# Transformer layer with modulated windowed attention and routed mixture of experts

A Trainium2 kernel in Tile, and a series of changes to it. Each change is traced through the code, then its result is given.

The kernel first loads activations and weights with DMAs from the sync queue and computes the modulation vectors and gates from `c_in`. A software pipeline over eight batches then runs QKV projection, transposes, soft-capped windowed attention, output projection and expert routing, with matmuls and transposes on TensorE, `Tanh` and `Exp` on ScalarE, and most elementwise work on VectorE and GpSimd. Its tiles come from the SBUF pools `wk` and `prob` and the PSUM pools `ps_m`, `ps_s` and `ps_o`, while `keep` holds per-batch results for the second half. After those pools close, a loop over 16 token blocks and 18 experts computes the up products, transposes them in groups and accumulates the down products in `ps_y`. Semaphores derived from the tile accesses order the engines, and a tile's first write waits for every access of the earlier tile in its slot.

## The inputs

The reference program's inputs, by name, type and shape:

~~~text
L0_attn_hidden_states: float32 [8, 256, 256]
L0_attn_Wq: float32 [256, 256]
L0_attn_Wk: float32 [64, 256]
L0_attn_Wv: float32 [64, 256]
L0_attn_Wo: float32 [256, 256]
L0_ffn_gate_w: float32 [16, 256]
L0_ffn_expert_bias: float32 [16]
L0_ffn_w1: float32 [16, 256, 176]
L0_ffn_w2: float32 [16, 176, 256]
L0_ffn_w3: float32 [16, 256, 176]
L0_ffn_sw1: float32 [256, 352]
L0_ffn_sw2: float32 [352, 256]
L0_ffn_sw3: float32 [256, 352]
L0_c: float32 [8, 256]
L0_wmod: float32 [256, 1536]
~~~

## The kernel

This version passes the check below.

~~~python
import math
from contextlib import ExitStack
import concourse.bass as bass
import concourse.tile as tile
from concourse import mybir
from concourse.masks import make_identity
from concourse._compat import with_exitstack
F32 = mybir.dt.float32
AF = mybir.ActivationFunctionType
ALU = mybir.AluOpType
AX = mybir.AxisListType
PSUM = bass.MemoryType.PSUM
P = 128
B, S, HID = 8, 256, 256
NT = S // P
NK = HID // P
H, KV, D = 8, 2, 32
REP = H // KV
NH = H + 2 * KV
SW = 64
SCALAR = 256.0
QK_EPS = 1e-6
LN_EPS = 1e-5
SOFTCAP = 30.0
E, INTER, NSH = 16, 176, 2
TOPK, G, TOPK_G = 4, 4, 2
EG = E // G
NE = E + NSH
FF = NE * INTER
NFC = (FF + P - 1) // P
GRP = 4
NGRP = (NFC + GRP - 1) // GRP
@with_exitstack
def kernel_body(
    ctx: ExitStack,
    tc: tile.TileContext,
    x_in: bass.AP,
    wqkvT: bass.AP,
    woT: bass.AP,
    gate_wT: bass.AP,
    expert_bias: bass.AP,
    w1: bass.AP,
    w2: bass.AP,
    w3: bass.AP,
    sw1: bass.AP,
    sw2: bass.AP,
    sw3: bass.AP,
    c_in: bass.AP,
    wmod: bass.AP,
    rope: bass.AP,
    out: bass.AP,
):
    nc = tc.nc
    const = ctx.enter_context(tc.tile_pool(name="const", bufs=1))
    keep = ctx.enter_context(tc.tile_pool(name="keep", bufs=B))
    c_sb = const.tile([B, HID], F32)
    nc.sync.dma_start(out=c_sb, in_=c_in)
    xs = []
    for b in range(B):
        xs.append(keep.tile([P, NT, HID], F32, tag="x", name=f"x_{b}"))
    def load_x(b):
        nc.sync.dma_start(out=xs[b], in_=x_in[b].rearrange("(t p) d -> p t d", p=P))
    load_x(0)
    mctx = ctx.enter_context(ExitStack())
    mp = mctx.enter_context(tc.tile_pool(name="modw", bufs=1))
    mps = mctx.enter_context(tc.tile_pool(name="modps", bufs=2, space=PSUM))
    wmod_sb = mp.tile([P, NK, 6 * HID], F32)
    nc.sync.dma_start(out=wmod_sb, in_=wmod.rearrange("(k p) n -> p k n", p=P))
    wqkv_sb = const.tile([P, NK, NH * D], F32)
    nc.sync.dma_start(out=wqkv_sb, in_=wqkvT.rearrange("(k p) n -> p k n", p=P))
    rope_sb = const.tile([P, NT, 2, D], F32)
    nc.sync.dma_start(out=rope_sb, in_=rope.rearrange("(t p) a d -> p t a d", p=P))
    load_x(1)
    wo_sb = const.tile([P, NK, HID], F32)
    nc.sync.dma_start(out=wo_sb, in_=woT.rearrange("(k p) n -> p k n", p=P))
    gw_sb = const.tile([P, NK, E], F32)
    nc.sync.dma_start(out=gw_sb, in_=gate_wT.rearrange("(k p) n -> p k n", p=P))
    bias_sb = const.tile([P, E], F32)
    nc.sync.dma_start(
        out=bias_sb,
        in_=expert_bias.rearrange("(o e) -> o e", o=1).to_broadcast([P, E]),
    )
    for b in range(2, B):
        load_x(b)
    w13_sb = const.tile([P, NK, NE, 2 * INTER], F32)
    w2_sb = const.tile([P, NFC, HID], F32)
    for e0 in range(0, E, EG):
        for half, w in enumerate((w1, w3)):
            for k in range(NK):
                nc.sync.dma_start(
                    out=w13_sb[:, k, e0 : e0 + EG, half * INTER : (half + 1) * INTER],
                    in_=w[e0 : e0 + EG, k * P : (k + 1) * P, :].rearrange("e p h -> p e h"),
                )
    for half, w in enumerate((sw1, sw3)):
        for k in range(NK):
            nc.sync.dma_start(
                out=w13_sb[:, k, E:NE, half * INTER : (half + 1) * INTER],
                in_=w[k * P : (k + 1) * P, :].rearrange("p (s h) -> p s h", s=NSH),
            )
    n_routed = E * INTER // P
    n_shared = NSH * INTER // P
    tail = NSH * INTER - n_shared * P
    w2_rows = w2.rearrange("e h d -> (e h) d")
    for c0 in range(0, n_routed, n_routed // 2):
        c1 = c0 + n_routed // 2
        nc.sync.dma_start(
            out=w2_sb[:, c0:c1, :],
            in_=w2_rows[c0 * P : c1 * P, :].rearrange("(c p) d -> p c d", p=P),
        )
    nc.sync.dma_start(
        out=w2_sb[:, n_routed : n_routed + n_shared, :],
        in_=sw2[0 : n_shared * P, :].rearrange("(c p) d -> p c d", p=P),
    )
    nc.sync.dma_start(out=w2_sb[:tail, NFC - 1, :], in_=sw2[n_shared * P :, :])
    ident = const.tile([P, P], F32)
    make_identity(nc, ident)
    nhalf = const.tile([P, NT * NH], F32)
    nc.gpsimd.memset(nhalf, -0.5)
    cap = const.tile([P, S + P], F32)
    nc.gpsimd.memset(cap, 1.0)
    nc.gpsimd.affine_select(
        out=cap[:, 0:S], in_=cap[:, 0:S], compare_op=ALU.is_ge, fill=-1.0,
        base=0, pattern=[[1, S]], channel_multiplier=-1,
    )
    nc.gpsimd.affine_select(
        out=cap[:, 0:S], in_=cap[:, 0:S], compare_op=ALU.is_ge, fill=-1.0,
        base=SW - 1, pattern=[[-1, S]], channel_multiplier=1,
    )
    nc.gpsimd.tensor_copy(cap[:, S : S + P], cap[:, 0:P])
    pmask = const.tile([P, P], F32)
    nc.gpsimd.memset(pmask, -1.0)
    nc.scalar.activation(pmask, pmask, AF.Exp, scale=SOFTCAP)
    lowG = const.tile([P, G, G], F32)
    lowE = const.tile([P, E, E], F32)
    for low, n in ((lowG, G), (lowE, E)):
        nc.gpsimd.memset(low, 1.0)
        nc.gpsimd.affine_select(
            out=low, in_=low, compare_op=ALU.is_gt, fill=0.0,
            base=0, pattern=[[1, n], [-1, n]], channel_multiplier=0,
        )
    pick = const.tile([B, B, P], F32)
    nc.vector.tensor_copy(pick, ident[0:B, 0:B].unsqueeze(2).to_broadcast([B, B, P]))
    gates = const.tile([B, 2, HID], F32)
    modT = const.tile([P, 4, NK, B], F32)
    mod_sb = mp.tile([B, 6, HID], F32)
    sig = mp.tile([B, HID], F32)
    nc.scalar.activation(sig, c_sb, AF.Exp, scale=-1.0)
    nc.vector.tensor_scalar(sig, sig, 1.0, None, ALU.add)
    nc.vector.reciprocal(sig, sig)
    sc = mp.tile([B, HID], F32)
    nc.vector.tensor_tensor(sc, c_sb, sig, ALU.mult)
    pt = mps.tile([P, NK, B], F32, tag="pt", name="scT_ps")
    for k in range(NK):
        nc.tensor.transpose(pt[:, k, :], sc[:, k * P : (k + 1) * P], ident[:B, :B])
    scT = mp.tile([P, NK, B], F32)
    nc.vector.tensor_copy(scT, pt)
    mod_flat = mod_sb.rearrange("p a d -> p (a d)")
    for n in range(3):
        pm = mps.tile([B, 512], F32, tag="pm", name=f"mod_ps_{n}")
        for k in range(NK):
            nc.tensor.matmul(
                out=pm,
                lhsT=scT[:, k, :],
                rhs=wmod_sb[:, k, n * 512 : (n + 1) * 512],
                start=(k == 0),
                stop=(k == NK - 1),
            )
        nc.vector.tensor_copy(mod_flat[:, n * 512 : (n + 1) * 512], pm)
    for a in (1, 4):
        nc.vector.tensor_scalar(mod_sb[:, a, :], mod_sb[:, a, :], 1.0, None, ALU.add)
    pt2 = mps.tile([P, 4, NK, B], F32, tag="pt", name="modT_ps")
    for i, a in enumerate((0, 1, 3, 4)):
        for k in range(NK):
            nc.tensor.transpose(
                pt2[:, i, k, :], mod_sb[:, a, k * P : (k + 1) * P], ident[:B, :B]
            )
    nc.vector.tensor_copy(modT, pt2)
    for i, a in enumerate((2, 5)):
        g = mod_sb[:, a, :]
        sgn = mp.tile([B, HID], F32, tag="sgn", name=f"sgn_{i}")
        nc.vector.tensor_scalar(sgn, g, 0.0, 2.0, ALU.is_ge, ALU.mult)
        mag = mp.tile([B, HID], F32, tag="mag", name=f"mag_{i}")
        nc.vector.scalar_tensor_tensor(mag, g, -1.0, g, ALU.mult, ALU.max)
        nc.vector.tensor_scalar(mag, mag, 0.25, None, ALU.max)
        nc.vector.scalar_tensor_tensor(gates[:, i, :], sgn, -1.0, mag, ALU.add, ALU.mult)
    mctx.close()
    gbs, h2Ts, cws = [], [], []
    with ExitStack() as actx:
        wk = actx.enter_context(tc.tile_pool(name="wk", bufs=2))
        prob = actx.enter_context(tc.tile_pool(name="prob", bufs=3))
        ps_m = actx.enter_context(tc.tile_pool(name="ps_m", bufs=2, space=PSUM))
        ps_s = actx.enter_context(tc.tile_pool(name="ps_s", bufs=2, space=PSUM))
        ps_o = actx.enter_context(tc.tile_pool(name="ps_o", bufs=2, space=PSUM))
        def misc(name):
            return ps_m.tile([P, 512], F32, tag="mm", name=name)
        def layernorm(src, name):
            st = wk.tile([P, NT, 6], F32, tag="ln_st", name=f"st_{name}")
            mv = wk.tile([P, NT, 2], F32, tag="ln_mv", name=f"mv_{name}")
            for t in range(NT):
                nc.vector.bn_stats(st[:, t, :], src[:, t, :])
                nc.vector.bn_aggr(mv[:, t, :], st[:, t, :])
            rs = wk.tile([P, NT, 1], F32, tag="ln_rs", name=f"rs_{name}")
            nc.vector.tensor_scalar(rs, mv[:, :, 1:2], LN_EPS, None, ALU.add)
            nc.gpsimd.tensor_tensor(rs[:, :, 0], rs[:, :, 0], nhalf[:, 0:NT], ALU.pow)
            xn = wk.tile([P, NT, HID], F32, tag="xn", name=f"xn_{name}")
            for t in range(NT):
                nc.vector.tensor_scalar(
                    xn[:, t, :], src[:, t, :], mv[:, t, 0:1], rs[:, t, :],
                    ALU.subtract, ALU.mult,
                )
            return xn
        def transposed(src, name):
            pt = misc(f"pt_{name}").rearrange("p (k s) -> p k s", k=NK)
            for k in range(NK):
                for t in range(NT):
                    nc.tensor.transpose(
                        pt[:, k, t * P : (t + 1) * P], src[:, t, k * P : (k + 1) * P], ident
                    )
            return pt
        def modulate(dst, pt, i, b):
            nc.vector.tensor_scalar(
                dst[:, 0, :], pt[:, 0, :], modT[:, i + 1, 0, b : b + 1],
                modT[:, i, 0, b : b + 1], ALU.mult, ALU.add,
            )
            nc.scalar.activation(
                dst[:, 1, :], pt[:, 1, :], AF.Identity,
                bias=modT[:, i, 1, b : b + 1], scale=modT[:, i + 1, 1, b : b + 1],
            )
        st1, st2, st3 = {}, {}, {}
        def qkv_stage(b):
            xn = layernorm(xs[b], f"a{b}")
            pt = transposed(xn, f"a{b}")
            hT = wk.tile([P, NK, S], F32, tag="hT", name=f"hT_{b}")
            modulate(hT, pt, 0, b)
            raw = wk.tile([P, NT, H + KV, D], F32, tag="raw", name=f"raw_{b}")
            r = wk.tile([P, NT, NH, D], F32, tag="r", name=f"r_{b}")
            for t in range(NT):
                pq = misc(f"pq_{b}_{t}")
                for k in range(NK):
                    nc.tensor.matmul(
                        out=pq[:, 0 : NH * D],
                        lhsT=hT[:, k, t * P : (t + 1) * P],
                        rhs=wqkv_sb[:, k, :],
                        start=(k == 0),
                        stop=(k == NK - 1),
                    )
                pqh = pq[:, 0 : NH * D].rearrange("p (h d) -> p h d", d=D)
                nc.scalar.copy(raw[:, t], pqh[:, 0 : H + KV, :])
                nc.scalar.copy(r[:, t, H + KV : NH, :], pqh[:, H + KV : NH, :])
            rot = wk.tile([P, NT, H + KV, D], F32, tag="scr", name=f"rot_{b}")
            hd = D // 2
            for t in range(NT):
                shape = [P, H + KV, D]
                nc.gpsimd.tensor_tensor(
                    r[:, t, 0 : H + KV, :], raw[:, t],
                    rope_sb[:, t, 0, :].unsqueeze(1).to_broadcast(shape), ALU.mult,
                )
            for lo, hi in ((0, hd), (hd, 0)):
                nc.vector.tensor_tensor(
                    rot[:, :, :, lo : lo + hd], raw[:, :, :, hi : hi + hd],
                    rope_sb[:, :, 1, lo : lo + hd].unsqueeze(2)
                    .to_broadcast([P, NT, H + KV, hd]),
                    ALU.mult,
                )
            nc.vector.tensor_tensor(
                r[:, :, 0 : H + KV, :], r[:, :, 0 : H + KV, :], rot, ALU.add
            )
            rf = r.rearrange("p t h d -> p (t h) d")
            n = NT * NH
            mean = wk.tile([P, n], F32, tag="mean", name=f"mean_{b}")
            nc.vector.tensor_reduce(mean, rf, AX.X, ALU.add)
            nc.vector.tensor_scalar(mean, mean, 1.0 / D, None, ALU.mult)
            nc.vector.tensor_tensor(
                rf, rf, mean.unsqueeze(2).to_broadcast([P, n, D]), ALU.subtract
            )
            sq = wk.tile([P, n, D], F32, tag="scr", name=f"sq_{b}")
            nc.scalar.activation(sq, rf, AF.Square)
            rstd = wk.tile([P, NT, NH], F32, tag="rstd", name=f"rstd_{b}")
            rstdf = rstd.rearrange("p t h -> p (t h)")
            nc.vector.tensor_reduce(rstdf, sq, AX.X, ALU.add)
            nc.vector.tensor_scalar(rstdf, rstdf, 1.0 / D, QK_EPS, ALU.mult, ALU.add)
            nc.gpsimd.tensor_tensor(rstdf, rstdf, nhalf, ALU.pow)
            qn = wk.tile([P, NT, H, D], F32, tag="qn", name=f"qn_{b}")
            nc.vector.tensor_tensor(
                qn, r[:, :, 0:H, :],
                rstd[:, :, 0:H].unsqueeze(3).to_broadcast([P, NT, H, D]), ALU.mult,
            )
            kn = wk.tile([P, NT, KV, REP, D], F32, tag="kn", name=f"kn_{b}")
            for t in range(NT):
                shape = [P, KV, REP, D]
                nc.gpsimd.tensor_tensor(
                    kn[:, t],
                    r[:, t, H : H + KV, :].unsqueeze(2).to_broadcast(shape),
                    rstd[:, t, H : H + KV].unsqueeze(2).unsqueeze(3).to_broadcast(shape),
                    ALU.mult,
                )
            va = wk.tile([P, NT, KV, D + 1], F32, tag="va", name=f"va_{b}", bufs=3)
            nc.gpsimd.memset(va[:, :, :, D : D + 1], 1.0)
            nc.vector.tensor_tensor(
                va[:, :, :, 0:D], r[:, :, H + KV : NH, :],
                rstd[:, :, H + KV : NH].unsqueeze(3).to_broadcast([P, NT, KV, D]), ALU.mult,
            )
            st1[b] = (qn, kn, va)
        def qk_transpose_stage(b):
            qn, kn, va = st1.pop(b)
            qT = wk.tile([P, NK, S], F32, tag="qT", name=f"qT_{b}")
            kT = wk.tile([P, KV, S], F32, tag="kT", name=f"kT_{b}")
            pt = transposed(qn.rearrange("p t h d -> p t (h d)"), f"q{b}")
            nc.scalar.copy(qT, pt)
            pt = transposed(kn.rearrange("p t g r d -> p t (g r d)"), f"k{b}")
            nc.vector.tensor_copy(kT, pt)
            st2[b] = (qT, kT, va)
        def attention_stage(b):
            qT, kT, va = st2.pop(b)
            at = wk.tile([P, NT, H, D], F32, tag="at", name=f"at_{b}")
            scale = SCALAR / math.sqrt(D) / SOFTCAP
            probs, outs = {}, {}
            def scores(pr):
                c = 2 * pr // REP
                ps = ps_s.tile([P, 2, 512], F32, tag="sc", name=f"sc_{b}_{pr}")
                for j in range(2):
                    r0 = ((2 * pr + j) % REP) * D
                    rows = slice(r0, r0 + D)
                    nc.tensor.matmul(
                        out=ps[:, j, 0:S], lhsT=kT[rows, c, 0:P], rhs=qT[rows, c, :],
                        start=True, stop=True,
                    )
                    nc.tensor.matmul(
                        out=ps[:, j, S : S + P], lhsT=kT[rows, c, P:S], rhs=qT[rows, c, P:S],
                        start=True, stop=True,
                    )
                th = prob.tile([P, 2, S + P], F32, tag="th", name=f"th_{b}_{pr}")
                nc.scalar.activation(th, ps[:, :, 0 : S + P], AF.Tanh, scale=scale)
                nc.vector.tensor_tensor(
                    th, th, cap.unsqueeze(1).to_broadcast([P, 2, S + P]), ALU.min
                )
                nc.scalar.activation(th, th, AF.Exp, scale=SOFTCAP)
                probs[pr] = th
            def values(pr):
                pe = probs.pop(pr)
                c = 2 * pr // REP
                if c not in outs:
                    outs[c] = ps_o.tile([P, NT, REP, 64], F32, tag="o", name=f"o_{b}_{c}")
                po = outs[c]
                for j in range(2):
                    i = (2 * pr + j) % REP
                    for t, blocks in enumerate(
                        (
                            (pe[:, j, 0:P], pmask),
                            (pe[:, j, P:S], pe[:, j, S : S + P]),
                        )
                    ):
                        for kb, lhsT in enumerate(blocks):
                            nc.tensor.matmul(
                                out=po[:, t, i, 0 : D + 1], lhsT=lhsT, rhs=va[:, kb, c, :],
                                start=(kb == 0), stop=(kb == NT - 1),
                            )
                if (2 * pr + 2) % REP == 0:
                    rec = wk.tile([P, NT, REP], F32, tag="rec", name=f"rec_{b}_{c}")
                    nc.vector.reciprocal(rec, po[:, :, :, D])
                    nc.vector.tensor_tensor(
                        at[:, :, c * REP : (c + 1) * REP, :], po[:, :, :, 0:D],
                        rec.unsqueeze(3).to_broadcast([P, NT, REP, D]), ALU.mult,
                    )
            npr = H // 2
            for pr in range(npr + 1):
                if pr < npr:
                    scores(pr)
                if pr >= 1:
                    values(pr - 1)
            st3[b] = at
        def project_stage(b):
            at = st3.pop(b)
            pg = misc(f"pg_{b}")
            nc.tensor.matmul(
                out=pg, lhsT=pick[:, b, :], rhs=gates.rearrange("p a d -> p (a d)"),
                start=True, stop=True,
            )
            ga = wk.tile([P, HID], F32, tag="ga", name=f"ga_{b}")
            gb = keep.tile([P, HID], F32, tag="gb", name=f"gb_{b}")
            nc.scalar.copy(ga, pg[:, 0:HID])
            nc.scalar.copy(gb, pg[:, HID : 2 * HID])
            pt = transposed(at.rearrange("p t h d -> p t (h d)"), f"o{b}")
            aT = wk.tile([P, NK, S], F32, tag="aT", name=f"aT_{b}")
            nc.scalar.copy(aT, pt)
            pw = misc(f"pw_{b}").rearrange("p (t d) -> p t d", t=NT)
            for t in range(NT):
                for k in range(NK):
                    nc.tensor.matmul(
                        out=pw[:, t, :], lhsT=aT[:, k, t * P : (t + 1) * P], rhs=wo_sb[:, k, :],
                        start=(k == 0), stop=(k == NK - 1),
                    )
            ao = wk.tile([P, NT, HID], F32, tag="ao", name=f"ao_{b}")
            nc.vector.tensor_tensor(
                ao, pw, ga.unsqueeze(1).to_broadcast([P, NT, HID]), ALU.mult
            )
            nc.gpsimd.tensor_tensor(xs[b], xs[b], ao, ALU.add)
            gbs.append(gb)
            st3[b] = layernorm(xs[b], f"f{b}")
        def route_stage(b):
            pt = transposed(st3.pop(b), f"f{b}")
            h2T = keep.tile([P, NK, S], F32, tag="h2T", name=f"h2T_{b}")
            modulate(h2T, pt, 2, b)
            h2Ts.append(h2T)
            pr = misc(f"pr_{b}")[:, 0 : NT * E].rearrange("p (t e) -> p t e", t=NT)
            for t in range(NT):
                for k in range(NK):
                    nc.tensor.matmul(
                        out=pr[:, t, :], lhsT=h2T[:, k, t * P : (t + 1) * P], rhs=gw_sb[:, k, :],
                        start=(k == 0), stop=(k == NK - 1),
                    )
            def small(shape, tag, bufs=2):
                return wk.tile(shape, F32, tag=tag, name=f"{tag}_{b}", bufs=bufs)
            sg = small([P, NT, E], "sg")
            nc.scalar.activation(sg, pr, AF.Exp, scale=-1.0)
            nc.vector.tensor_scalar(sg, sg, 1.0, None, ALU.add)
            nc.vector.reciprocal(sg, sg)
            sb = small([P, NT, E], "sb")
            nc.vector.tensor_tensor(
                sb, sg, bias_sb.unsqueeze(1).to_broadcast([P, NT, E]), ALU.add
            )
            gs = small([P, NT, G], "gs")
            nc.vector.tensor_reduce(
                gs, sb.rearrange("p t (g e) -> p t g e", g=G), AX.X, ALU.max
            )
            def beaten(v, n, low, tag):
                shape = [P, NT, n, n]
                mine = v.unsqueeze(3).to_broadcast(shape)
                other = v.unsqueeze(2).to_broadcast(shape)
                gt = small(shape, f"gt{tag}", 1)
                nc.vector.tensor_tensor(gt, other, mine, ALU.is_gt)
                eq = small(shape, f"eq{tag}", 1)
                nc.vector.tensor_tensor(eq, other, mine, ALU.is_equal)
                for t in range(NT):
                    nc.gpsimd.tensor_tensor(eq[:, t], eq[:, t], low, ALU.mult)
                nc.vector.tensor_tensor(gt, gt, eq, ALU.add)
                return gt
            gtg = beaten(gs, G, lowG, "g")
            rg = small([P, NT, G], "rg")
            nc.vector.tensor_reduce(rg, gtg, AX.X, ALU.add)
            gm = small([P, NT, G, EG], "gm")
            nc.vector.tensor_scalar(
                gm, rg.unsqueeze(3).to_broadcast([P, NT, G, EG]), float(TOPK_G), None, ALU.is_lt
            )
            gmf = gm.rearrange("p t g e -> p t (g e)")
            gte = beaten(sb, E, lowE, "e")
            nc.vector.tensor_tensor(
                gte, gte, gmf.unsqueeze(2).to_broadcast([P, NT, E, E]), ALU.mult
            )
            re = small([P, NT, E], "re")
            nc.vector.tensor_reduce(re, gte, AX.X, ALU.add)
            nc.vector.scalar_tensor_tensor(re, re, float(TOPK), gmf, ALU.is_lt, ALU.mult)
            nc.vector.tensor_tensor(re, re, sg, ALU.mult)
            ws = small([P, NT], "ws")
            nc.vector.tensor_reduce(ws, re, AX.X, ALU.add)
            nc.vector.reciprocal(ws, ws)
            cw = keep.tile([P, NT, NE], F32, tag="cw", name=f"cw_{b}")
            nc.gpsimd.memset(cw[:, :, E:NE], 1.0)
            nc.vector.tensor_tensor(
                cw[:, :, 0:E], re, ws.unsqueeze(2).to_broadcast([P, NT, E]), ALU.mult
            )
            cws.append(cw)
        for s in range(B + 2):
            if 0 <= s - 1 < B:
                qk_transpose_stage(s - 1)
            if s < B:
                qkv_stage(s)
            if 0 <= s - 2 < B:
                project_stage(s - 2)
            if 0 <= s - 1 < B:
                attention_stage(s - 1)
            if 0 <= s - 2 < B:
                route_stage(s - 2)
    hp = ctx.enter_context(tc.tile_pool(name="hp", bufs=2))
    sp = ctx.enter_context(tc.tile_pool(name="sp", bufs=3))
    ps_u = ctx.enter_context(tc.tile_pool(name="ps_u", bufs=3, space=PSUM))
    ps_t = ctx.enter_context(tc.tile_pool(name="ps_t", bufs=2, space=PSUM))
    ps_y = ctx.enter_context(tc.tile_pool(name="ps_y", bufs=2, space=PSUM))
    hs, hTs, ys = {}, {}, {}
    def up(u, e):
        b, t = divmod(u, NT)
        if e == 0:
            hs[u] = hp.tile([P, FF], F32, tag="h", name=f"h_{u}")
        pu = ps_u.tile([P, 512], F32, tag="u", name=f"u_{u}_{e}")
        for k in range(NK):
            nc.tensor.matmul(
                out=pu[:, 0 : 2 * INTER],
                lhsT=h2Ts[b][:, k, t * P : (t + 1) * P],
                rhs=w13_sb[:, k, e, :],
                start=(k == 0), stop=(k == NK - 1),
            )
        si = sp.tile([P, INTER], F32, tag="si", name=f"si_{u}_{e}")
        nc.scalar.activation(si, pu[:, 0:INTER], AF.Silu)
        nc.vector.scalar_tensor_tensor(
            hs[u][:, e * INTER : (e + 1) * INTER], si, cws[b][:, t, e : e + 1],
            pu[:, INTER : 2 * INTER], ALU.mult, ALU.mult,
        )
    def chunks(g):
        return [(i, c, min(P, FF - c * P)) for i, c in enumerate(range(g * GRP, min(NFC, (g + 1) * GRP)))]
    def turn(u, g):
        pt = ps_t.tile([P, GRP, P], F32, tag="t", name=f"t_{u}_{g}")
        hT = sp.tile([P, GRP, P], F32, tag="ht", name=f"ht_{u}_{g}")
        for i, c, n in chunks(g):
            nc.tensor.transpose(pt[:n, i, :], hs[u][:, c * P : c * P + n], ident)
        last = chunks(g)
        n = last[0][2]
        dst, src = hT[:n, 0 : len(last), :], pt[:n, 0 : len(last), :]
        if g % 2 == 0:
            nc.vector.tensor_copy(dst, src)
        else:
            nc.scalar.copy(dst, src)
        hTs[u, g] = hT
    def down(u, g):
        b, t = divmod(u, NT)
        if g == 0:
            ys[u] = ps_y.tile([P, 512], F32, tag="y", name=f"y_{u}")
        y = ys[u]
        hT = hTs.pop((u, g))
        for i, c, n in chunks(g):
            nc.tensor.matmul(
                out=y[:, 0:HID], lhsT=hT[:n, i, :], rhs=w2_sb[:n, c, :],
                start=(c == 0), stop=(c == NFC - 1),
            )
        if g == NGRP - 1:
            o = sp.tile([P, HID], F32, tag="o", name=f"out_{u}")
            nc.vector.tensor_tensor(o, y[:, 0:HID], gbs[b], ALU.mult)
            nc.gpsimd.tensor_tensor(o, o, xs[b][:, t, :], ALU.add)
            nc.sync.dma_start(out=out[b, t * P : (t + 1) * P, :], in_=o)
    todo = {}
    nu = B * NT
    for u in range(nu):
        for g in range(NGRP):
            done = u * NE + (min(FF, (g + 1) * GRP * P) - 1) // INTER
            todo.setdefault(done + 2, []).append((turn, u, g))
            todo.setdefault(done + 3, []).append((down, u, g))
    for i in range(nu * NE + 4):
        if i < nu * NE:
            up(*divmod(i, NE))
        for f, u, g in todo.pop(i, ()):
            f(u, g)
    assert not todo
def _rope_tables(np):
    inv = np.float32(1.0) / np.power(
        np.float32(1000000.0), np.arange(0, D, 2, dtype=np.float32) / np.float32(D)
    ).astype(np.float32)
    freqs = np.arange(S, dtype=np.float32)[:, None] * inv[None, :]
    cos, sin = np.cos(freqs), np.sin(freqs)
    return np.stack(
        [np.concatenate([cos, cos], -1), np.concatenate([-sin, sin], -1)], axis=1
    ).astype(np.float32)
def kernel(**inputs):
    import numpy as _np
    import concourse.bacc as _bacc
    import concourse.tile as _tile
    from concourse import mybir as _mybir
    from concourse.bass_utils import run_bass_kernel_spmd as _run
    a = {k: _np.asarray(v) for k, v in inputs.items()}
    feeds = [
        ("x", a["L0_attn_hidden_states"]),
        (
            "wqkvT",
            _np.concatenate([a["L0_attn_Wq"], a["L0_attn_Wk"], a["L0_attn_Wv"]], axis=0).T,
        ),
        ("woT", a["L0_attn_Wo"].T),
        ("gate_wT", a["L0_ffn_gate_w"].T),
        ("expert_bias", a["L0_ffn_expert_bias"]),
        ("w1", a["L0_ffn_w1"]),
        ("w2", a["L0_ffn_w2"]),
        ("w3", a["L0_ffn_w3"]),
        ("sw1", a["L0_ffn_sw1"]),
        ("sw2", a["L0_ffn_sw2"]),
        ("sw3", a["L0_ffn_sw3"]),
        ("c", a["L0_c"]),
        ("wmod", a["L0_wmod"]),
        ("rope", _rope_tables(_np)),
    ]
    nc = _bacc.Bacc("TRN2", target_bir_lowering=False, num_devices=1)
    arrays, args = {}, []
    for name, v in feeds:
        v = _np.ascontiguousarray(v)
        arrays[f"in_{name}_dram"] = v
        args.append(
            nc.dram_tensor(
                f"in_{name}_dram", v.shape, _mybir.dt.from_np(v.dtype), kind="ExternalInput"
            ).ap()
        )
    args.append(nc.dram_tensor("out_0_dram", (B, S, HID), F32, kind="ExternalOutput").ap())
    with _tile.TileContext(nc) as tc:
        kernel_body(tc, *args)
    r = _run(nc, [arrays], core_ids=[0])
    return r.results[0]["out_0_dram"]
~~~

## The check

Each version is built for the chip and then run in the instruction-level simulator with its race detector on. The run must end, and the outputs must be finite and agree with the reference within bounds. A version can fail by a data race (a PSUM bank conflict among them), a semaphore race, a deadlock, NaN or inf, wrong values, a read of memory that it has not written, or a refusal by the build. The simulator fills memory that was never written with NaN and refuses most reads of bytes that still belong to an earlier tile. Tile gives a tile its slot at its first write; tiles of one tag take their slots in the order in which the code first writes them, while other ready work may be reordered; a deadlock over slots is found when the kernel is built.

## Change 1, to the kernel above

~~~diff
--- before.py
+++ after.py
@@ -188,9 +188,9 @@
     with ExitStack() as actx:
         wk = actx.enter_context(tc.tile_pool(name="wk", bufs=2))
         prob = actx.enter_context(tc.tile_pool(name="prob", bufs=3))
-        ps_m = actx.enter_context(tc.tile_pool(name="ps_m", bufs=2, space=PSUM))
+        ps_m = actx.enter_context(tc.tile_pool(name="ps_m", bufs=3, space=PSUM))
         ps_s = actx.enter_context(tc.tile_pool(name="ps_s", bufs=2, space=PSUM))
-        ps_o = actx.enter_context(tc.tile_pool(name="ps_o", bufs=2, space=PSUM))
+        ps_o = actx.enter_context(tc.tile_pool(name="ps_o", bufs=1, space=PSUM))
         def misc(name):
             return ps_m.tile([P, 512], F32, tag="mm", name=name)
         def layernorm(src, name):
~~~

The change gives `ps_m` a third buffer and leaves `ps_o` with one, while `ps_s` stays at two. Two things are to be checked: whether the first write of each `o` tile in `values` waits until `rec` and `at` have been computed from the previous one, and whether `ps_m`, `ps_s` and `ps_o` together fit the eight PSUM banks.

Since `c = 2 * pr // REP`, `values(0)` and `values(1)` fill the first `o` tile of a batch, and `values(2)` and `values(3)` the second. At `pr` 1 and 3 VectorE reads the tile twice, in `nc.vector.reciprocal(rec, po[:, :, :, D])` and in the product into `at`. These are its only readers, and both stand in the code ahead of the first matmul into the next `o` tile, so with one slot that matmul waits for both. The reads need the tile's own matmuls, one of two `rec` slots and an `at` slot. `at_{b}` takes the slot of batch `b - 2`, whose last reader, `project_stage(b - 2)`, is called one step earlier. No read waits for the later `o` tile, so the wait ends.

An `mm` tile of 512 fp32 fills one 2 KiB bank, and three slots take 3. An `sc` tile of 2 × 512 fp32 takes two banks, and two slots take 4. The `o` tile has 2 × 4 × 64 = 512 fp32, one bank. The sum is 8, and `mctx.close()` has already given back the banks of `modps`.

Verdict: it passes the check.

Result: the version passed the check.

## Change 2, to the kernel above

~~~diff
--- before.py
+++ after.py
@@ -229,9 +229,11 @@
         st1, st2, st3 = {}, {}, {}
         def qkv_stage(b):
             xn = layernorm(xs[b], f"a{b}")
+            yield
             pt = transposed(xn, f"a{b}")
             hT = wk.tile([P, NK, S], F32, tag="hT", name=f"hT_{b}")
             modulate(hT, pt, 0, b)
+            yield
             raw = wk.tile([P, NT, H + KV, D], F32, tag="raw", name=f"raw_{b}")
             r = wk.tile([P, NT, NH, D], F32, tag="r", name=f"r_{b}")
             for t in range(NT):
@@ -247,6 +249,7 @@
                 pqh = pq[:, 0 : NH * D].rearrange("p (h d) -> p h d", d=D)
                 nc.scalar.copy(raw[:, t], pqh[:, 0 : H + KV, :])
                 nc.scalar.copy(r[:, t, H + KV : NH, :], pqh[:, H + KV : NH, :])
+            yield
             rot = wk.tile([P, NT, H + KV, D], F32, tag="scr", name=f"rot_{b}")
             hd = D // 2
             for t in range(NT):
@@ -265,6 +268,7 @@
             nc.vector.tensor_tensor(
                 r[:, :, 0 : H + KV, :], r[:, :, 0 : H + KV, :], rot, ALU.add
             )
+            yield
             rf = r.rearrange("p t h d -> p (t h) d")
             n = NT * NH
             mean = wk.tile([P, n], F32, tag="mean", name=f"mean_{b}")
@@ -273,6 +277,7 @@
             nc.vector.tensor_tensor(
                 rf, rf, mean.unsqueeze(2).to_broadcast([P, n, D]), ALU.subtract
             )
+            yield
             sq = wk.tile([P, n, D], F32, tag="scr", name=f"sq_{b}")
             nc.scalar.activation(sq, rf, AF.Square)
             rstd = wk.tile([P, NT, NH], F32, tag="rstd", name=f"rstd_{b}")
@@ -280,6 +285,7 @@
             nc.vector.tensor_reduce(rstdf, sq, AX.X, ALU.add)
             nc.vector.tensor_scalar(rstdf, rstdf, 1.0 / D, QK_EPS, ALU.mult, ALU.add)
             nc.gpsimd.tensor_tensor(rstdf, rstdf, nhalf, ALU.pow)
+            yield
             qn = wk.tile([P, NT, H, D], F32, tag="qn", name=f"qn_{b}")
             nc.vector.tensor_tensor(
                 qn, r[:, :, 0:H, :],
@@ -366,10 +372,12 @@
             for pr in range(npr + 1):
                 if pr < npr:
                     scores(pr)
+                    yield
                 if pr >= 1:
                     values(pr - 1)
+                    yield
             st3[b] = at
-        def project_stage(b):
+        def project_and_route_stage(b):
             at = st3.pop(b)
             pg = misc(f"pg_{b}")
             nc.tensor.matmul(
@@ -380,9 +388,11 @@
             gb = keep.tile([P, HID], F32, tag="gb", name=f"gb_{b}")
             nc.scalar.copy(ga, pg[:, 0:HID])
             nc.scalar.copy(gb, pg[:, HID : 2 * HID])
+            yield
             pt = transposed(at.rearrange("p t h d -> p t (h d)"), f"o{b}")
             aT = wk.tile([P, NK, S], F32, tag="aT", name=f"aT_{b}")
             nc.scalar.copy(aT, pt)
+            yield
             pw = misc(f"pw_{b}").rearrange("p (t d) -> p t d", t=NT)
             for t in range(NT):
                 for k in range(NK):
@@ -396,9 +406,10 @@
             )
             nc.gpsimd.tensor_tensor(xs[b], xs[b], ao, ALU.add)
             gbs.append(gb)
-            st3[b] = layernorm(xs[b], f"f{b}")
-        def route_stage(b):
-            pt = transposed(st3.pop(b), f"f{b}")
+            yield
+            xn = layernorm(xs[b], f"f{b}")
+            yield
+            pt = transposed(xn, f"f{b}")
             h2T = keep.tile([P, NK, S], F32, tag="h2T", name=f"h2T_{b}")
             modulate(h2T, pt, 2, b)
             h2Ts.append(h2T)
@@ -415,6 +426,7 @@
             nc.scalar.activation(sg, pr, AF.Exp, scale=-1.0)
             nc.vector.tensor_scalar(sg, sg, 1.0, None, ALU.add)
             nc.vector.reciprocal(sg, sg)
+            yield
             sb = small([P, NT, E], "sb")
             nc.vector.tensor_tensor(
                 sb, sg, bias_sb.unsqueeze(1).to_broadcast([P, NT, E]), ALU.add
@@ -435,6 +447,7 @@
                     nc.gpsimd.tensor_tensor(eq[:, t], eq[:, t], low, ALU.mult)
                 nc.vector.tensor_tensor(gt, gt, eq, ALU.add)
                 return gt
+            yield
             gtg = beaten(gs, G, lowG, "g")
             rg = small([P, NT, G], "rg")
             nc.vector.tensor_reduce(rg, gtg, AX.X, ALU.add)
@@ -443,6 +456,7 @@
                 gm, rg.unsqueeze(3).to_broadcast([P, NT, G, EG]), float(TOPK_G), None, ALU.is_lt
             )
             gmf = gm.rearrange("p t g e -> p t (g e)")
+            yield
             gte = beaten(sb, E, lowE, "e")
             nc.vector.tensor_tensor(
                 gte, gte, gmf.unsqueeze(2).to_broadcast([P, NT, E, E]), ALU.mult
@@ -463,14 +477,17 @@
         for s in range(B + 2):
             if 0 <= s - 1 < B:
                 qk_transpose_stage(s - 1)
+            running = []
+            if 0 <= s - 1 < B:
+                running.append(attention_stage(s - 1))
             if s < B:
-                qkv_stage(s)
+                running.append(qkv_stage(s))
             if 0 <= s - 2 < B:
-                project_stage(s - 2)
-            if 0 <= s - 1 < B:
-                attention_stage(s - 1)
-            if 0 <= s - 2 < B:
-                route_stage(s - 2)
+                running.append(project_and_route_stage(s - 2))
+            while running:
+                for stage in list(running):
+                    if next(stage, running) is running:
+                        running.remove(stage)
     hp = ctx.enter_context(tc.tile_pool(name="hp", bufs=2))
     sp = ctx.enter_context(tc.tile_pool(name="sp", bufs=3))
     ps_u = ctx.enter_context(tc.tile_pool(name="ps_u", bufs=3, space=PSUM))
~~~

The change turns the attention, QKV and merged project-and-route stages into generators and advances those of one step in round-robin. Two things are to be checked: whether the interleaved first writes to shared tags such as `mm`, `xn` and `ln_st` always find a slot whose earlier readers can finish, and whether each entry of `st1`, `st2` and `st3` is set before the stage that pops it runs.

Each `mm` tile of the generators is written and read between two neighbouring `yield` lines: `pt` up to `modulate`, `pq` up to its copies, `pg` up to `gb`, the `o` transpose up to `aT`, `pw` up to `ao`, and `pr` up to `Exp`; the two of `qk_transpose_stage` are written and read within its plain call. Every earlier `mm` reader therefore precedes the next `mm` write. The `ln_st`, `ln_mv` and `ln_rs` tiles live inside one `layernorm` call. `xn_a` is written in round 1 and read in round 2; `xn_f` is written in round 4 and read in round 5. A `th` tile takes its slot from three tiles back, whose `values` call has already been made. Code order itself satisfies every slot wait, so no circle forms.

`while running` exhausts all generators before the next step. `st1[s]` is set at the end of `qkv_stage(s)` and popped at the start of step `s + 1`. `st2[s - 1]` is set by the plain call `qk_transpose_stage(s - 1)` before the attention generator's first `next` pops it. `st3[b]` is set as attention ends, and the merged stage pops it one step later.

Verdict: it passes the check.

Result: the version passed the check.

## Change 3, on top of change 1

~~~diff
--- before.py
+++ after.py
@@ -188,8 +188,8 @@
     with ExitStack() as actx:
         wk = actx.enter_context(tc.tile_pool(name="wk", bufs=2))
         prob = actx.enter_context(tc.tile_pool(name="prob", bufs=3))
-        ps_m = actx.enter_context(tc.tile_pool(name="ps_m", bufs=3, space=PSUM))
-        ps_s = actx.enter_context(tc.tile_pool(name="ps_s", bufs=2, space=PSUM))
+        ps_m = actx.enter_context(tc.tile_pool(name="ps_m", bufs=4, space=PSUM))
+        ps_s = actx.enter_context(tc.tile_pool(name="ps_s", bufs=1, space=PSUM))
         ps_o = actx.enter_context(tc.tile_pool(name="ps_o", bufs=1, space=PSUM))
         def misc(name):
             return ps_m.tile([P, 512], F32, tag="mm", name=name)
@@ -390,7 +390,7 @@
                         out=pw[:, t, :], lhsT=aT[:, k, t * P : (t + 1) * P], rhs=wo_sb[:, k, :],
                         start=(k == 0), stop=(k == NK - 1),
                     )
-            ao = wk.tile([P, NT, HID], F32, tag="ao", name=f"ao_{b}")
+            ao = wk.tile([P, NT, HID], F32, tag="ao", name=f"ao_{b}", bufs=1)
             nc.vector.tensor_tensor(
                 ao, pw, ga.unsqueeze(1).to_broadcast([P, NT, HID]), ALU.mult
             )
~~~

The change gives `ps_m` a fourth buffer and leaves one each for `ps_s` and the `ao` tag. Two things are to be checked: whether `scores` can refill the single `sc` tile without a circular wait on the `Tanh` activation or on `values`, and whether each write of `ao` follows the GpSimd addition into `xs[b]` that reads the previous one.

`scores(pr)` writes `sc` with four matmuls, and its `Tanh` is the tile's only reader. The single slot makes the next `scores` matmul wait for that `Tanh`. `Tanh` writes `th`, which has three slots, so it needs the tile three back to be free. Within a batch that tile's last reader is `values(pr - 3)`, called two iterations earlier; for `pr` 0 to 2 it belongs to the preceding batch. `values` in turn needs its own `th`, `va` and the single `o` slot, which is freed by the `rec` and `at` instructions printed before the next `o` write. Every wait points to an earlier call, so no circle closes. The banks are 4 for `mm`, 2 for `sc` and 1 for `o`, seven of eight.

VectorE writes `ao` once per `project_stage`, and `nc.gpsimd.tensor_tensor(xs[b], xs[b], ao, ALU.add)` is the only reader. With one slot the write for batch `b` waits for the addition of batch `b - 1`. That addition needs its own `ao` and the earlier accesses of `xs[b - 1]`, all ahead of it in the code, so it completes and frees the slot.

Verdict: it passes the check.

Result: the version passed the check.

## Change 4, to the kernel above

~~~diff
--- before.py
+++ after.py
@@ -22,6 +22,7 @@
 QK_EPS = 1e-6
 LN_EPS = 1e-5
 SOFTCAP = 30.0
+SIG_MIN = -87.0
 E, INTER, NSH = 16, 176, 2
 TOPK, G, TOPK_G = 4, 4, 2
 EG = E // G
@@ -190,7 +191,7 @@
         prob = actx.enter_context(tc.tile_pool(name="prob", bufs=3))
         ps_m = actx.enter_context(tc.tile_pool(name="ps_m", bufs=2, space=PSUM))
         ps_s = actx.enter_context(tc.tile_pool(name="ps_s", bufs=2, space=PSUM))
-        ps_o = actx.enter_context(tc.tile_pool(name="ps_o", bufs=2, space=PSUM))
+        ps_o = actx.enter_context(tc.tile_pool(name="ps_o", bufs=1, space=PSUM))
         def misc(name):
             return ps_m.tile([P, 512], F32, tag="mm", name=name)
         def layernorm(src, name):
@@ -314,7 +315,7 @@
             qT, kT, va = st2.pop(b)
             at = wk.tile([P, NT, H, D], F32, tag="at", name=f"at_{b}")
             scale = SCALAR / math.sqrt(D) / SOFTCAP
-            probs, outs = {}, {}
+            probs, sums = {}, {}
             def scores(pr):
                 c = 2 * pr // REP
                 ps = ps_s.tile([P, 2, 512], F32, tag="sc", name=f"sc_{b}_{pr}")
@@ -339,35 +340,45 @@
             def values(pr):
                 pe = probs.pop(pr)
                 c = 2 * pr // REP
-                if c not in outs:
-                    outs[c] = ps_o.tile([P, NT, REP, 64], F32, tag="o", name=f"o_{b}_{c}")
-                po = outs[c]
-                for j in range(2):
-                    i = (2 * pr + j) % REP
-                    for t, blocks in enumerate(
-                        (
-                            (pe[:, j, 0:P], pmask),
-                            (pe[:, j, P:S], pe[:, j, S : S + P]),
+                pv = ps_o.tile([D + 1, 2, S], F32, tag="pv", name=f"pv_{b}_{pr}")
+                nc.tensor.matmul(
+                    out=pv, lhsT=va[:, 0, c, :], rhs=pe[:, :, 0:S], start=True, stop=False
+                )
+                nc.tensor.matmul(
+                    out=pv[:, :, P:S], lhsT=va[:, 1, c, :], rhs=pe[:, :, S : S + P],
+                    start=False, stop=False,
+                )
+                nc.tensor.matmul(
+                    out=pv[:, :, 0:P], lhsT=va[:, 1, c, :],
+                    rhs=pmask.unsqueeze(1).to_broadcast([P, 2, P]),
+                    start=False, stop=True,
+                )
+                vs = prob.tile([D + 1, 2, S], F32, tag="vs", name=f"vs_{b}_{pr}", bufs=2)
+                nc.scalar.copy(vs, pv)
+                sums[pr] = vs
+            def normalise(pr):
+                vs = sums.pop(pr)
+                po = ps_o.tile([P, NT, 2, 64], F32, tag="po", name=f"po_{b}_{pr}")
+                for t in range(NT):
+                    for j in range(2):
+                        nc.tensor.transpose(
+                            po[:, t, j, 0 : D + 1], vs[:, j, t * P : (t + 1) * P],
+                            ident[: D + 1, : D + 1],
                         )
-                    ):
-                        for kb, lhsT in enumerate(blocks):
-                            nc.tensor.matmul(
-                                out=po[:, t, i, 0 : D + 1], lhsT=lhsT, rhs=va[:, kb, c, :],
-                                start=(kb == 0), stop=(kb == NT - 1),
-                            )
-                if (2 * pr + 2) % REP == 0:
-                    rec = wk.tile([P, NT, REP], F32, tag="rec", name=f"rec_{b}_{c}")
-                    nc.vector.reciprocal(rec, po[:, :, :, D])
-                    nc.vector.tensor_tensor(
-                        at[:, :, c * REP : (c + 1) * REP, :], po[:, :, :, 0:D],
-                        rec.unsqueeze(3).to_broadcast([P, NT, REP, D]), ALU.mult,
-                    )
+                rec = wk.tile([P, NT, 2], F32, tag="rec", name=f"rec_{b}_{pr}")
+                nc.vector.reciprocal(rec, po[:, :, :, D])
+                nc.vector.tensor_tensor(
+                    at[:, :, 2 * pr : 2 * pr + 2, :], po[:, :, :, 0:D],
+                    rec.unsqueeze(3).to_broadcast([P, NT, 2, D]), ALU.mult,
+                )
             npr = H // 2
-            for pr in range(npr + 1):
+            for pr in range(npr + 2):
                 if pr < npr:
                     scores(pr)
-                if pr >= 1:
+                if 0 <= pr - 1 < npr:
                     values(pr - 1)
+                if pr >= 2:
+                    normalise(pr - 2)
             st3[b] = at
         def project_stage(b):
             at = st3.pop(b)
@@ -390,7 +401,7 @@
                         out=pw[:, t, :], lhsT=aT[:, k, t * P : (t + 1) * P], rhs=wo_sb[:, k, :],
                         start=(k == 0), stop=(k == NK - 1),
                     )
-            ao = wk.tile([P, NT, HID], F32, tag="ao", name=f"ao_{b}")
+            ao = wk.tile([P, NT, HID], F32, tag="ao", name=f"ao_{b}", bufs=1)
             nc.vector.tensor_tensor(
                 ao, pw, ga.unsqueeze(1).to_broadcast([P, NT, HID]), ALU.mult
             )
@@ -412,7 +423,8 @@
             def small(shape, tag, bufs=2):
                 return wk.tile(shape, F32, tag=tag, name=f"{tag}_{b}", bufs=bufs)
             sg = small([P, NT, E], "sg")
-            nc.scalar.activation(sg, pr, AF.Exp, scale=-1.0)
+            nc.vector.tensor_scalar(sg, pr, SIG_MIN, None, ALU.max)
+            nc.scalar.activation(sg, sg, AF.Exp, scale=-1.0)
             nc.vector.tensor_scalar(sg, sg, 1.0, None, ALU.add)
             nc.vector.reciprocal(sg, sg)
             sb = small([P, NT, E], "sb")
~~~

The change computes the value product transposed into `pv`, transposes it back in a new `normalise` step, clamps the router logits and cuts buffers of `ps_o` and `ao`. Two things are to be checked: whether the three matmuls into `pv` accumulate the right key blocks under their start flags, and whether the `pv` and `po` tags fit PSUM beside `ps_m` and `ps_s`.

`pe[:, :, 0:S]` holds keys 0–127 for all 256 queries, `pe[:, :, S : S + P]` keys 128–255 for queries 128–255, and `pmask` keys 128–255 for queries 0–127. `pv` has 2 × 256 fp32, one bank. The matmul with `start=True` writes all 512 columns on 33 partitions. The Trainium skill, page "PSUM — Partial Sum Buffer", says that such a matmul clears the written bits and sets those it writes, and that one without the flag adds where bits are set. The second matmul thus adds into `pv[:, :, P:S]` and the third into `pv[:, :, 0:P]`, so every query receives both key blocks.

`mm` takes 2 banks, `sc` 4, `pv` and `po` one each: eight. The copy to `vs` frees `pv`, two VectorE reads free `po`, and `normalise(pr - 2)` frees a `vs` slot before `values(pr)`.

In SBUF, `const`, `keep` and `wk` take 93,280 + 42,240 + 62,176 bytes of about 208 KiB. About 15,296 are left, and `prob` needs 3 × 3,072 + 2 × 2,048 = 13,312. The clamp keeps `Exp` at or below e^87, finite in fp32.

Verdict: it passes the check.

Result: the version passed the check.

## Change 5, on top of change 4

~~~diff
--- before.py
+++ after.py
@@ -22,7 +22,6 @@
 QK_EPS = 1e-6
 LN_EPS = 1e-5
 SOFTCAP = 30.0
-SIG_MIN = -87.0
 E, INTER, NSH = 16, 176, 2
 TOPK, G, TOPK_G = 4, 4, 2
 EG = E // G
@@ -189,8 +188,8 @@
     with ExitStack() as actx:
         wk = actx.enter_context(tc.tile_pool(name="wk", bufs=2))
         prob = actx.enter_context(tc.tile_pool(name="prob", bufs=3))
-        ps_m = actx.enter_context(tc.tile_pool(name="ps_m", bufs=2, space=PSUM))
-        ps_s = actx.enter_context(tc.tile_pool(name="ps_s", bufs=2, space=PSUM))
+        ps_m = actx.enter_context(tc.tile_pool(name="ps_m", bufs=4, space=PSUM))
+        ps_s = actx.enter_context(tc.tile_pool(name="ps_s", bufs=1, space=PSUM))
         ps_o = actx.enter_context(tc.tile_pool(name="ps_o", bufs=1, space=PSUM))
         def misc(name):
             return ps_m.tile([P, 512], F32, tag="mm", name=name)
@@ -423,8 +422,7 @@
             def small(shape, tag, bufs=2):
                 return wk.tile(shape, F32, tag=tag, name=f"{tag}_{b}", bufs=bufs)
             sg = small([P, NT, E], "sg")
-            nc.vector.tensor_scalar(sg, pr, SIG_MIN, None, ALU.max)
-            nc.scalar.activation(sg, sg, AF.Exp, scale=-1.0)
+            nc.scalar.activation(sg, pr, AF.Exp, scale=-1.0)
             nc.vector.tensor_scalar(sg, sg, 1.0, None, ALU.add)
             nc.vector.reciprocal(sg, sg)
             sb = small([P, NT, E], "sb")
~~~

The change removes `SIG_MIN` and the router clamp, raises `ps_m` to four buffers and lowers `ps_s` to one. Two things are to be checked: whether `ps_m`, `ps_s` and both tags of `ps_o` fit the eight PSUM banks, and whether `sg` stays finite and correct when `Exp` reads `pr` directly.

An `mm` tile is one bank, so four slots take 4. The single `sc` tile of 2 × 512 fp32 takes 2. `pv` has 512 fp32, and `po` has 2 × 2 × 64 = 256 fp32 padded to a bank, so the two tags of `ps_o` take 2. The sum is 8. With one `sc` slot, the matmuls of `scores(pr)` wait for the preceding `Tanh`. That `Tanh` needs the `th` slot of three tiles back, released by an earlier `values` call. `values` needs the copy out of `pv` and a `vs` slot, released by an earlier `normalise`. Each wait points backwards in code order, so the slot turns over.

Four matmuls write `pr`, and ScalarE's `Exp` is now its only reader. The removed clamp altered only logits below −87, where the sigmoid is under 1.7e-38. Unclamped, `Exp` stays within fp32 down to about −88.7. For logits down to there `sg` is therefore finite after the reciprocal and agrees to that size. The restored line is also the one with which the first kernel passed.

Verdict: it passes the check.

Result: the version passed the check.

## Change 6, on top of change 4

~~~diff
--- before.py
+++ after.py
@@ -145,7 +145,8 @@
     modT = const.tile([P, 4, NK, B], F32)
     mod_sb = mp.tile([B, 6, HID], F32)
     sig = mp.tile([B, HID], F32)
-    nc.scalar.activation(sig, c_sb, AF.Exp, scale=-1.0)
+    nc.vector.tensor_scalar(sig, c_sb, SIG_MIN, None, ALU.max)
+    nc.scalar.activation(sig, sig, AF.Exp, scale=-1.0)
     nc.vector.tensor_scalar(sig, sig, 1.0, None, ALU.add)
     nc.vector.reciprocal(sig, sig)
     sc = mp.tile([B, HID], F32)
@@ -423,8 +424,7 @@
             def small(shape, tag, bufs=2):
                 return wk.tile(shape, F32, tag=tag, name=f"{tag}_{b}", bufs=bufs)
             sg = small([P, NT, E], "sg")
-            nc.vector.tensor_scalar(sg, pr, SIG_MIN, None, ALU.max)
-            nc.scalar.activation(sg, sg, AF.Exp, scale=-1.0)
+            nc.scalar.activation(sg, pr, AF.Exp, scale=-1.0)
             nc.vector.tensor_scalar(sg, sg, 1.0, None, ALU.add)
             nc.vector.reciprocal(sg, sg)
             sb = small([P, NT, E], "sb")
~~~

The change moves the `SIG_MIN` clamp from the router logits to the conditioning input, where `sig` is now clamped before its exponential. Two things are to be checked: whether the in-place `Exp` on `sig` reads the clamped copy of `c_sb` complete, and whether `sg` holds the right finite sigmoid when `Exp` reads `pr` unclamped.

`nc.vector.tensor_scalar(sig, c_sb, SIG_MIN, None, ALU.max)` writes all `[B, HID]` elements of `sig` on VectorE, after the DMA that fills `c_sb`. `nc.scalar.activation(sig, sig, AF.Exp, scale=-1.0)` then reads and overwrites the same tile. This is a read after a write on a tracked tile, so a semaphore holds ScalarE until the VectorE instruction completes. The add and `nc.vector.reciprocal(sig, sig)` follow through the same tile. `c_sb` is never overwritten, so the product `sc` still takes the unclamped input. For inputs of −87 or more the maximum returns the input itself, and the largest exponential, e^87, fits fp32.

`pr` is filled by four matmuls and read once, by `Exp` into `sg`. Down to a logit of about −88.7 the exponential is finite in fp32, and 1 / (1 + `Exp`) is the sigmoid. For such logits `sg` is finite once the reciprocal has run, and the line is again the one with which the first kernel passed. The diff adds no tile and alters no `bufs`, so the pools keep their sizes.

Verdict: it passes the check.

Result: the version passed the check.

## Change 7, on top of change 4

~~~diff
--- before.py
+++ after.py
@@ -145,7 +145,8 @@
     modT = const.tile([P, 4, NK, B], F32)
     mod_sb = mp.tile([B, 6, HID], F32)
     sig = mp.tile([B, HID], F32)
-    nc.scalar.activation(sig, c_sb, AF.Exp, scale=-1.0)
+    nc.vector.tensor_scalar(sig, c_sb, SIG_MIN, None, ALU.max)
+    nc.scalar.activation(sig, sig, AF.Exp, scale=-1.0)
     nc.vector.tensor_scalar(sig, sig, 1.0, None, ALU.add)
     nc.vector.reciprocal(sig, sig)
     sc = mp.tile([B, HID], F32)
@@ -401,7 +402,7 @@
                         out=pw[:, t, :], lhsT=aT[:, k, t * P : (t + 1) * P], rhs=wo_sb[:, k, :],
                         start=(k == 0), stop=(k == NK - 1),
                     )
-            ao = wk.tile([P, NT, HID], F32, tag="ao", name=f"ao_{b}", bufs=1)
+            ao = wk.tile([P, NT, HID], F32, tag="ao", name=f"ao_{b}")
             nc.vector.tensor_tensor(
                 ao, pw, ga.unsqueeze(1).to_broadcast([P, NT, HID]), ALU.mult
             )
~~~

The change clamps the conditioning input at `SIG_MIN` before its exponential and returns the `ao` tag to the two buffers of `wk`. Two things are to be checked: whether `wk` with a second `ao` fits in an SBUF partition beside `const`, `keep` and `prob`, and whether `sig` after the clamp still yields the sigmoid of `c_sb` within bounds.

Before `prob` opens, `const`, `keep` and `wk` are already placed, and `mctx.close()` has returned `modw`. With rows padded to 32 bytes, `const` takes 93,280 bytes of each partition, of which `w13_sb` is 50,688 and `w2_sb` 25,600. `keep` takes 8 × (2,048 + 1,024 + 2,048 + 160) = 42,240. In `wk` the two-buffer tags, now with `ao` among them, sum to 29,120, so 58,240. `va` adds 3 × 544 = 1,632, and the single-buffer `gt` and `eq` tiles 4,352, for 64,224 in all.

The Trainium skill, page "SBUF — State Buffer", gives 224 KiB per partition less 16 KiB of descriptor scratch: 212,992 bytes. The three pools use 199,744, which leaves at most 13,248. `wk` itself fits, but `prob` opens next with three `th` of 3,072 and two `vs` of 2,048, or 13,312 bytes. That exceeds the remainder.

The clamp on `sig` changes values only below −87 and adds no tile, so it does no harm. The build stops where `prob` is allocated.

Verdict: the build refuses it.

Result: the version was refused by the build.

~~~text
ValueError: Not enough space for pool "prob" with 13 kb per partition, max_allocated=0 in MemoryType.SB. There was 12.78125 kb per partition left
  Pool allocated at kernel.py:192
  line 602, in kernel: kernel_body(tc, *args)
~~~

## Change 8, on top of change 6

~~~diff
--- before.py
+++ after.py
@@ -192,7 +192,7 @@
         prob = actx.enter_context(tc.tile_pool(name="prob", bufs=3))
         ps_m = actx.enter_context(tc.tile_pool(name="ps_m", bufs=2, space=PSUM))
         ps_s = actx.enter_context(tc.tile_pool(name="ps_s", bufs=2, space=PSUM))
-        ps_o = actx.enter_context(tc.tile_pool(name="ps_o", bufs=1, space=PSUM))
+        ps_o = actx.enter_context(tc.tile_pool(name="ps_o", bufs=2, space=PSUM))
         def misc(name):
             return ps_m.tile([P, 512], F32, tag="mm", name=name)
         def layernorm(src, name):
@@ -424,7 +424,8 @@
             def small(shape, tag, bufs=2):
                 return wk.tile(shape, F32, tag=tag, name=f"{tag}_{b}", bufs=bufs)
             sg = small([P, NT, E], "sg")
-            nc.scalar.activation(sg, pr, AF.Exp, scale=-1.0)
+            nc.vector.tensor_scalar(sg, pr, SIG_MIN, None, ALU.max)
+            nc.scalar.activation(sg, sg, AF.Exp, scale=-1.0)
             nc.vector.tensor_scalar(sg, sg, 1.0, None, ALU.add)
             nc.vector.reciprocal(sg, sg)
             sb = small([P, NT, E], "sb")
~~~

The change raises `ps_o` from one buffer to two and restores the `SIG_MIN` clamp on the router logits. Two things are to be checked: whether the clamped `sg` still yields the sigmoid of `pr` that routing needs, and whether the `pv` and `po` tags of `ps_o` fit the eight PSUM banks together with `ps_m` and `ps_s`.

`nc.vector.tensor_scalar(sg, pr, SIG_MIN, None, ALU.max)` writes `sg` on VectorE, and the in-place `Exp` on ScalarE is ordered after it through that tile. Logits of −87 or more pass unaltered, and the largest exponential, e^87, is finite in fp32. The add and the reciprocal then give the sigmoid, so this place holds.

The pools open in the order `wk`, `prob`, `ps_m`, `ps_s`, `ps_o`. SBUF has room, because `ao` keeps `bufs=1`: `prob` needs 13,312 bytes of about 15,296 left. In PSUM, two `mm` tiles of 512 fp32 take 2 of the eight banks. Two `sc` tiles of 2 × 512 fp32 take 4, so two banks remain when `ps_o` opens.

`ps_o` has two tags, and each gets its own buffers. `pv` fills a bank with 2 × 256 fp32, and `po` is padded to a bank. At `bufs=2` the pool asks for 2 × 2 = 4 banks, and the total is ten. Allocation of `ps_o` cannot succeed, so no program is built.

Verdict: the build refuses it.

Result: the version was refused by the build.

~~~text
ValueError: Not enough space for pool "ps_o" with 8 kb per partition, max_allocated=0 in MemoryType.PSUM. There was 2 banks left
  Pool allocated at kernel.py:195
  line 602, in kernel: kernel_body(tc, *args)
~~~

## Change 9, on top of change 4

~~~diff
--- before.py
+++ after.py
@@ -22,7 +22,6 @@
 QK_EPS = 1e-6
 LN_EPS = 1e-5
 SOFTCAP = 30.0
-SIG_MIN = -87.0
 E, INTER, NSH = 16, 176, 2
 TOPK, G, TOPK_G = 4, 4, 2
 EG = E // G
@@ -401,7 +400,7 @@
                         out=pw[:, t, :], lhsT=aT[:, k, t * P : (t + 1) * P], rhs=wo_sb[:, k, :],
                         start=(k == 0), stop=(k == NK - 1),
                     )
-            ao = wk.tile([P, NT, HID], F32, tag="ao", name=f"ao_{b}", bufs=1)
+            ao = wk.tile([P, NT, HID], F32, tag="ao", name=f"ao_{b}")
             nc.vector.tensor_tensor(
                 ao, pw, ga.unsqueeze(1).to_broadcast([P, NT, HID]), ALU.mult
             )
@@ -423,8 +422,7 @@
             def small(shape, tag, bufs=2):
                 return wk.tile(shape, F32, tag=tag, name=f"{tag}_{b}", bufs=bufs)
             sg = small([P, NT, E], "sg")
-            nc.vector.tensor_scalar(sg, pr, SIG_MIN, None, ALU.max)
-            nc.scalar.activation(sg, sg, AF.Exp, scale=-1.0)
+            nc.scalar.activation(sg, pr, AF.Exp, scale=-1.0)
             nc.vector.tensor_scalar(sg, sg, 1.0, None, ALU.add)
             nc.vector.reciprocal(sg, sg)
             sb = small([P, NT, E], "sb")
~~~

The change removes `SIG_MIN` and the router clamp and returns the `ao` tag to the two buffers of `wk`. Two things are to be checked: whether `sg` stays finite and correct when `Exp` reads `pr` directly, and whether `wk` with a second `ao` fits in an SBUF partition beside `const`, `keep` and `prob`.

`Exp` now reads `pr` straight from PSUM, after its four matmuls, and writes `sg`. Down to a logit of about −88.7 the exponential fits fp32. `SIG_MIN` has no other use, so its removal leaves no dangling name. This place holds, for the restored line is the one with which the first kernel passed.

The `ao` tag holds 2 × 256 fp32, or 2,048 bytes, in each buffer of `wk`. With two of them `wk` needs 2 × 29,120 for its two-buffer tags, 1,632 for the three `va` and 4,352 for the single `gt` and `eq` tiles: 64,224 bytes, rows padded to 32. `const` takes 93,280 and `keep` 8 × 5,280 = 42,240, so 199,744 are gone. The Trainium skill, page "SBUF — State Buffer", leaves 208 KiB, or 212,992 bytes, after the descriptor scratch. At most 13,248 remain.

`prob` opens right after `wk`. Its three `th` tiles of 3,072 bytes and two `vs` tiles of 2,048 need 13,312. The request is larger than the remainder, and the allocation of `prob` ends the build.

Verdict: the build refuses it.

Result: the version was refused by the build.

~~~text
ValueError: Not enough space for pool "prob" with 13 kb per partition, max_allocated=0 in MemoryType.SB. There was 12.78125 kb per partition left
  Pool allocated at kernel.py:190
  line 599, in kernel: kernel_body(tc, *args)
~~~

## Change 10, on top of change 4

~~~diff
--- before.py
+++ after.py
@@ -22,7 +22,6 @@
 QK_EPS = 1e-6
 LN_EPS = 1e-5
 SOFTCAP = 30.0
-SIG_MIN = -87.0
 E, INTER, NSH = 16, 176, 2
 TOPK, G, TOPK_G = 4, 4, 2
 EG = E // G
@@ -191,7 +190,7 @@
         prob = actx.enter_context(tc.tile_pool(name="prob", bufs=3))
         ps_m = actx.enter_context(tc.tile_pool(name="ps_m", bufs=2, space=PSUM))
         ps_s = actx.enter_context(tc.tile_pool(name="ps_s", bufs=2, space=PSUM))
-        ps_o = actx.enter_context(tc.tile_pool(name="ps_o", bufs=1, space=PSUM))
+        ps_o = actx.enter_context(tc.tile_pool(name="ps_o", bufs=2, space=PSUM))
         def misc(name):
             return ps_m.tile([P, 512], F32, tag="mm", name=name)
         def layernorm(src, name):
@@ -423,8 +422,7 @@
             def small(shape, tag, bufs=2):
                 return wk.tile(shape, F32, tag=tag, name=f"{tag}_{b}", bufs=bufs)
             sg = small([P, NT, E], "sg")
-            nc.vector.tensor_scalar(sg, pr, SIG_MIN, None, ALU.max)
-            nc.scalar.activation(sg, sg, AF.Exp, scale=-1.0)
+            nc.scalar.activation(sg, pr, AF.Exp, scale=-1.0)
             nc.vector.tensor_scalar(sg, sg, 1.0, None, ALU.add)
             nc.vector.reciprocal(sg, sg)
             sb = small([P, NT, E], "sb")
~~~

The change removes `SIG_MIN` and the router clamp and raises `ps_o` from one buffer to two. Two things are to be checked: whether the `pv` and `po` tags of `ps_o` fit the eight PSUM banks together with `ps_m` and `ps_s`, and whether `sg` stays finite and correct when `Exp` reads `pr` directly.

`ps_m` opens first with two `mm` tiles of 512 fp32, one bank each. `ps_s` follows with `bufs=2`, and its `sc` tile is `[P, 2, 512]`, two banks, so it takes 4. Six of the eight banks are gone and two remain.

`ps_o` opens last and holds two tags with separate slots. `pv` is `[D + 1, 2, S]`, 512 fp32 per partition and a whole bank. `po` is `[P, NT, 2, 64]`, 256 fp32, and is padded to a bank. At two buffers each, the pool asks for 4 banks against the two left, ten in all. SBUF is not reached as a limit: `prob` needs 13,312 bytes, and with `ao` at `bufs=1` the pools ahead of it leave about 15,296.

The router line is sound. `Exp` reads `pr` once its four matmuls are complete and stays finite in fp32 down to a logit of about −88.7. The fault is the bank count alone, and the build stops at the allocation of `ps_o`.

Verdict: the build refuses it.

Result: the version was refused by the build.

~~~text
ValueError: Not enough space for pool "ps_o" with 8 kb per partition, max_allocated=0 in MemoryType.PSUM. There was 2 banks left
  Pool allocated at kernel.py:193
  line 599, in kernel: kernel_body(tc, *args)
~~~
